# A change to a kernel

A Trainium2 kernel in raw Bass. Each change is traced through the code before it is run; then its result is given, and at the end why.

## The inputs

From the reference program:

~~~python
kernel_name = 'mk_early_fusion_d2_tok_img768_r4_703fcb'
~~~

The reference program's inputs, by name, type and shape:

~~~text
x: float32 [16, 3, 96, 96]
txt: float32 [16, 32, 192]
L0_tok_W: float32 [192, 768]
L0_attn_norm_scale: float32 [192]
L0_attn_norm_bias: float32 [192]
L0_attn_W_attn: float32 [192, 576]
L0_attn_b_attn: float32 [576]
L0_attn_W_proj: float32 [192, 192]
L0_attn_b_proj: float32 [192]
L0_attn_sinks: float32 [12]
L0_attn_rezero: float32 [1]
L0_ffn_Wr: float32 [16, 192]
L0_ffn_W1: float32 [16, 192, 768]
L0_ffn_b1: float32 [16, 768]
L0_ffn_W2: float32 [16, 768, 192]
L0_ffn_b2: float32 [16, 192]
L1_attn_qkv_weight: float32 [576, 192]
L1_attn_qkv_bias: float32 [576]
L1_attn_proj_weight: float32 [192, 192]
L1_attn_proj_bias: float32 [192]
L1_ffn_enc_w: float32 [192, 64]
L1_ffn_enc_b: float32 [64]
L1_ffn_sw_w: float32 [64, 8]
L1_ffn_sw_b: float32 [8]
L1_ffn_w1: float32 [8, 192, 64]
L1_ffn_b1: float32 [8, 64]
L1_ffn_w2: float32 [8, 64, 192]
L1_ffn_b2: float32 [8, 192]
~~~

## The kernel

This version passes the check below. Parts that the changes do not touch are left out, as marked.

~~~python
from contextlib import ExitStack
import concourse.bass as bass
from concourse import mybir
ALU = mybir.AluOpType
ACT = mybir.ActivationFunctionType
F32 = mybir.dt.float32
BF16 = mybir.dt.bfloat16
U32 = mybir.dt.uint32
I32 = mybir.dt.int32
AX_X = mybir.AxisListType.X
P = 128
B = 16
NPATCH = 36
NTXT = 32
T = NPATCH + NTXT
C = 192
C1 = C - P
C2 = C // 2
HEADS = 12
HD = C // HEADS
SLOT = 32
NG = HEADS // 4
PF = 6
TOK = B * T
NT = -(-TOK // P)
TOKP = NT * P
LASTN = TOK - (NT - 1) * P
HALFB = B // 2
HALFC = HALFB * NPATCH
E0, F0 = 16, 768
E1, R1 = 8, 64
FC = F0 // P
RC = E1 * R1 // P
TOPK = 2
S = P
NBLK = (TOPK * TOK + E0 * (S - 1)) // S
NPICK = TOPK * NT
MAXB = -(-TOK // S)
ROUND = 12582912.0
EPS = 1e-5
MASKED = -1.0e30
UPS = [(0, 384), (384, 768), (768, TOK)]
TURNS = [("x", 0), ("x", 1), ("x", 2), ("x", 3), ("x", 4), ("x", 5), ("n", 0), ("x", 6), ("n", 1), ("x", 7), ("n", 2),
         ("x", 8), ("n", 3), ("n", 4), ("n", 5), ("n", 6), ("n", 7), ("n", 8)]
TURN_AT = {turn: pos for pos, turn in enumerate(TURNS)}
TURN_BANK = {("x", 1): 3, ("x", 2): 4, ("n", 8): 3}
def rows_of(i):
    return P if i < NT - 1 else LASTN
def cols_of(i):
    return slice(i * P, i * P + rows_of(i))
def batch_cols(b):
    return slice(b * T, (b + 1) * T)
def last_tile(b):
    return (b * T + T - 1) // P
def pieces(i):
    lo, hi = i * P, i * P + rows_of(i)
# ... lines 57 to 61 left out
        lo = end
    return out
def fusion_kernel(nc, t, out):
    with ExitStack() as ctx:
        def sb(name, shape, dt=F32):
            return ctx.enter_context(nc.sbuf_tensor(name, shape, dt))
        def sem(name):
            return ctx.enter_context(nc.semaphore(name))
        bank = [ctx.enter_context(nc.psum_tensor(f"bank{i}", [P, 512], F32)) for i in range(4)]
        quad = ctx.enter_context(nc.psum_tensor("quad", [P, 4, 512], F32))
        bank += [quad[:, j, :] for j in range(4)]
        ident = sb("ident", [P, P])
# ... lines 74 to 80 left out
        qkv_w0 = [sb(f"qkv_w0_{l}", [P, 3 * C]) for l in range(2)]
# ... lines 82 to 86 left out
        router0, router1 = sb("router0", [P, E0]), sb("router1", [C1, E0])
# ... lines 88 to 95 left out
        XT0, XT1 = sb("XT0", [P, TOKP]), sb("XT1", [C1 + 1, TOKP])
        xn_all = sb("xn_all", [P, NT, C])
        stats = sb("stats", [P, 2, 6])
        mv = sb("mv", [P, 4, NT, 2])
        rs_v, rs_y, rs_t = (sb(x, [P, 4, NT]) for x in ("rs_v", "rs_y", "rs_t"))
        rstd = sb("rstd", [P, 4, NT])
        halfm = sb("halfm", [P, 1])
        rope_a, rope_b = sb("rope_a", [P, 2 * HEADS, HD]), sb("rope_b", [P, 2 * HEADS, HD])
        qks = sb("qks", [P, 2, 2 * HEADS, SLOT])
        qT = sb("qT", [P, NG, TOK])
# ... lines 106 to 114 left out
        encT = sb("encT", [R1 + 1, TOKP])
# ... lines 116 to 160 left out
        ident_in, txt_in, qkv_in, attn_in, late_in = (sem(x) for x in ("ident_in", "txt_in", "qkv_in", "attn_in", "late_in"))
# ... lines 162 to 171 left out
        bn_done, stats_done, rstd_done = ([sem(f"{x}_{kind}") for kind in ("x", "n")] for x in ("bn_done", "stats_done", "rstd_done"))
# ... lines 173 to 187 left out
        ln_rows = nc.dram_tensor("ln_rows", (TOK, C), F32, kind="Internal").ap()
        PADROW = TOPK * TOKP
        y_rows = nc.dram_tensor("y_rows", (PADROW + NBLK * S, C), F32, kind="Internal").ap()
# ... lines 191 to 210 left out
        QKV_IN, ATTN_IN, LATE_IN = 16 * len(qkv_consts), 16 * len(attn_consts), 16 * len(late_consts)
        POOL_FILLS, DVE_FILLS, CONSTS = 8, 8, 3
        LNS = [(0, 4), (4, NT - 1)]
        def tile_no(l, i):
            return NT * l + i + 1
        def batch_no(l, b):
            return B * l + b + 1
        def turn_no(l, turn):
            return len(TURNS) * l + TURN_AT[turn] + 1
        def blk(m, k):
            return 2 * m + k, k % 2, m + k // 2 + 1
        def positive(x):
            return not isinstance(x, int) or x > 0
# ... lines 224 to 247 left out
            def expert_of(j):
                e = sp.value_load(expert_i[0:1, bass.ds(j, 1)], min_val=0, max_val=E0 - 1)
                return bass.ds(e, 1)
# ... lines 251 to 292 left out
        def _(pool):
            nc.gpsimd.memset(zeros[:, :], 0.0).then_inc(pool_filled, 1)
            nc.gpsimd.memset(ones16[:, :], 1.0).then_inc(pool_filled, 1)
            nc.gpsimd.memset(XT0[:, TOK:TOKP], 0.0).then_inc(pool_filled, 1)
            nc.gpsimd.memset(XT1[0:C1, TOK:TOKP], 0.0).then_inc(pool_filled, 1)
            nc.gpsimd.memset(encT[:, :], 1.0).then_inc(pool_filled, 1)
            nc.gpsimd.memset(minus1[:, :], -1.0).then_inc(pool_filled, 1)
            for p in range(2):
                nc.gpsimd.memset(xs1[p][:, :], 1.0).then_inc(pool_filled, 1)
            nc.gpsimd.memset(halfm[:, :], -0.5).then_inc(rs_step, 1)
            pool.wait_ge(rs_step, 1)
            rs_count = [1]
            def rstd_of(phase, i):
                n = rows_of(i)
                v, y, w = (x[0:n, phase, i:i + 1] for x in (rs_v, rs_y, rs_t))
                pool.wait_ge(stats_done[phase % 2], tile_no(phase // 2, i))
                nc.gpsimd.tensor_scalar(v, mv[0:n, phase, i, 1:2], EPS, None, ALU.add).then_inc(rs_step, 1)
                pool.wait_ge(rs_step, rs_count[0] + 1)
                nc.gpsimd.tensor_tensor(y, v, halfm[0:n, :], ALU.pow).then_inc(rs_step, 1)
                pool.wait_ge(rs_step, rs_count[0] + 2)
                nc.gpsimd.tensor_tensor(w, v, y, ALU.mult).then_inc(rs_step, 1)
                pool.wait_ge(rs_step, rs_count[0] + 3)
                nc.gpsimd.tensor_tensor(w, w, y, ALU.mult).then_inc(rs_step, 1)
                pool.wait_ge(rs_step, rs_count[0] + 4)
                nc.gpsimd.tensor_scalar(w, w, -0.5, 1.5, ALU.mult, ALU.add).then_inc(rs_step, 1)
                pool.wait_ge(rs_step, rs_count[0] + 5)
                nc.gpsimd.tensor_tensor(rstd[0:n, phase, i:i + 1], w, y, ALU.mult).then_inc(rstd_done[phase % 2], 1)
                rs_count[0] += 5
            def rope_add(i):
                n = rows_of(i)
                pool.wait_ge(rope_mul, i + 1)
                if i >= 2:
                    pool.wait_ge(kT_ps, i - 1)
                nc.gpsimd.tensor_tensor(qks[0:n, i % 2, :, 0:HD], rope_a[0:n, :, :], rope_b[0:n, :, :],
                                        ALU.add).then_inc(qk_done, 1)
            def add_ln(i):
                n = rows_of(i)
                pool.wait_ge(nx_done, i + 1)
                nc.gpsimd.tensor_tensor(h[0:n, i, :], h[0:n, i, :], xn_all[0:n, i, :], ALU.add).then_inc(hadd_done, 1)
            def attention(l):
                for i in range(4):
                    rstd_of(2 * l, i)
                if l == 0:
                    pool.wait_ge(dve_filled, DVE_FILLS)
                    rope_add(0)
                    rope_add(1)
                for b in range(B):
                    if b % 2 == 1:
                        if l == 0 and (b + 3) // 2 < NT:
                            rope_add((b + 3) // 2)
                        if (b + 1) // 2 + 3 < NT:
                            rstd_of(2 * l, (b + 1) // 2 + 3)
                        if l == 0 and b >= 5:
                            add_ln((b - 5) // 2)
                    elif b >= 4:
                        rstd_of(2 * l + 1, (b - 4) // 2)
                for i in range(6, NT):
                    rstd_of(2 * l + 1, i)
                if l == 0:
                    for i in range(6, NT):
                        add_ln(i)
            pool.wait_ge(txt_in, 32)
            for dst, src in ((XT0, txt0), (XT1, txt1)):
                k = src.shape[0]
                nc.gpsimd.tensor_copy(dst[0:k, 0:TOK].rearrange("c (b t) -> c b t", t=T)[:, :, NPATCH:T],
                                      src[:, :].rearrange("c (b t) -> c b t", t=NTXT)).then_inc(txt_set, 1)
            pool.wait_ge(attn_in, ATTN_IN)
            nc.gpsimd.tensor_copy(kT[:, :, :, T], sinkcol[:, :].unsqueeze(2).to_broadcast([P, NG, B])).then_inc(consts_set, 1)
            attention(0)
            nc.gpsimd.tensor_copy(tri16[:, :], tri_in[:, :]).then_inc(tri_set, 1)
            pool.wait_ge(late_in, LATE_IN)
            nc.gpsimd.tensor_copy(sel16[:, :], sel_in[:, :]).then_inc(sel_set, 1)
# ... lines 365 to 369 left out
            def take_waits():
                nc.gpsimd.tensor_tensor(tick[:, :], tokn[0:1, 0:1], tokn[0:1, 0:1], ALU.add)
# ... lines 372 to 407 left out
        def _(act):
            def keep_turn(l, turn):
                kind, i = turn
                n, src = rows_of(i), bank[TURN_BANK.get(turn, 0)]
                act.wait_ge(turn_ps, turn_no(l, turn))
                if l == 0 and kind == "x":
                    nc.scalar.activation(XT0[:, cols_of(i)], src[:, 0:n], ACT.Identity, bias=ln0[:, 1:2], scale=ln0[:, 0:1])
                    nc.scalar.activation(XT1[0:C1, cols_of(i)], src[0:C1, P:P + n], ACT.Identity, bias=ln1[:, 1:2],
                                         scale=ln1[:, 0:1]).then_inc(turn_sb, 1)
                else:
                    nc.scalar.copy(XT0[:, cols_of(i)], src[:, 0:n])
                    nc.scalar.copy(XT1[0:C1, cols_of(i)], src[0:C1, P:P + n]).then_inc(turn_sb, 1)
            def attention(l):
                KW = T + 1 if l == 0 else T
                def keep_v(b):
                    act.wait_ge(v_ps, batch_no(l, b))
                    if batch_no(l, b) > 3:
                        act.wait_ge(pv_ps, batch_no(l, b) - 3)
                    nc.scalar.copy(vz[0:T, b % 3, :, 0:HD], bank[2][0:T, 0:C].rearrange("p (h d) -> p h d", d=HD)).then_inc(v_sb, 1)
                def keep_qk(i):
                    n = rows_of(i)
                    act.wait_ge(qT_ps, tile_no(l, i))
                    nc.scalar.copy(qT[:, :, cols_of(i)],
                                   bank[2][:, 0:NG * P].rearrange("p (g n) -> p g n", g=NG)[:, :, 0:n]).then_inc(qT_sb, 1)
                    act.wait_ge(kT_ps, tile_no(l, i))
                    src = bank[1][:, 0:NG * P].rearrange("p (g n) -> p g n", g=NG)
                    for b, t0, r0, n in pieces(i):
                        ins = nc.scalar.copy(kT[:, :, b, t0:t0 + n], src[:, :, r0:r0 + n])
                    ins.then_inc(kT_sb, 1)
                def exp(b):
                    act.wait_ge(sT_ps, batch_no(l, b))
                    if batch_no(l, b) > 2:
                        act.wait_ge(pv_ps, batch_no(l, b) - 2)
                    nc.scalar.activation(pT[0:KW, b % 2, :, :, :].rearrange("p j g q -> p j (g q)"), quad[0:KW, :, 0:NG * T],
                                         ACT.Exp, scale=0.25).then_inc(exp_done, 1)
                def keep_pv(b):
                    act.wait_ge(pv_ps, batch_no(l, b))
                    if batch_no(l, b) > 2:
                        act.wait_ge(pvT_ps, batch_no(l, b) - 2)
                    nc.scalar.copy(pvs[:, b % 2, :, :].rearrange("p g q -> p (g q)"), bank[3][:, 0:NG * T]).then_inc(pvs_sb, 1)
                def keep_o(b):
                    act.wait_ge(oT_ps, batch_no(l, b))
                    nc.scalar.copy(oT[0:C2, :, batch_cols(b)],
                                   bank[3][0:C2, 0:2 * T].rearrange("p (k q) -> p k q", k=2)).then_inc(oT_sb, 1)
                for i in range(3):
                    keep_turn(l, ("x", i))
                keep_v(0)
                keep_qk(0)
                for b in range(B):
                    if b + 1 < B:
                        keep_v(b + 1)
                    if b >= 1:
                        keep_pv(b - 1)
                    if b % 2 == 0 and b // 2 + 1 < NT:
                        keep_qk(b // 2 + 1)
                    exp(b)
                    if b >= 1:
                        keep_o(b - 1)
                    if b % 2 == 1 and (b + 1) // 2 + 2 < NT:
                        keep_turn(l, ("x", (b + 1) // 2 + 2))
                    if b % 2 == 0 and b >= 6:
                        keep_turn(l, ("n", (b - 6) // 2))
                keep_turn(l, ("n", 5))
                keep_pv(B - 1)
                keep_turn(l, ("n", 6))
                keep_o(B - 1)
                keep_turn(l, ("n", 7))
                keep_turn(l, ("n", 8))
            act.wait_ge(pool_filled, POOL_FILLS)
            nc.scalar.activation(warm[:, :], ones16[0:1, 0:1], ACT.Exp)
            act.wait_ge(front_ps, 2)
            cols = lambda x: x[:, 0:HALFC].rearrange("c (b t) -> c b t", t=NPATCH)
            tokens = lambda x: x[:, HALFB * T:TOK].rearrange("c (b t) -> c b t", t=T)[:, :, 0:NPATCH]
            nc.scalar.copy(tokens(XT0[:, :]), cols(bank[1][:, :]))
            nc.scalar.copy(tokens(XT1[0:C1, :]), cols(bank[2][C1:P, :])).then_inc(front_sb1, 1)
            for i in range(NT):
                act.wait_ge(hT_ps, i + 1)
                nc.scalar.copy(h[0:rows_of(i), i, :], bank[3 + i % 5][0:rows_of(i), 0:C]).then_inc(h_sb, 1)
            act.wait_ge(qkv_in, QKV_IN)
            act.wait_ge(dve_filled, DVE_FILLS)
            attention(0)
            act.wait_ge(route_step, 2)
            nc.scalar.activation(r1[:, :, :], r1[:, :, :], ACT.Exp).then_inc(route_exp, 1)
            def keep_block(m, k):
                j, p, u = blk(m, k)
                act.wait_ge(xg_ps, j + 1)
                if positive(j - 1):
                    act.wait_ge(hid_ps, 2 * (j - 1))
                nc.scalar.copy(xs0[p][:, :], bank[0][:, 0:S]).then_inc(xs_sb, 1)
                nc.scalar.copy(xs1[p][0:C1, :], bank[0][0:C1, S:2 * S]).then_inc(xs_sb, 1)
            def gelu_block(m, k):
                j, p, u = blk(m, k)
                if positive(j - 1):
                    act.wait_ge(blk_ps, j - 1)
                act.wait_ge(hid_ps, 2 * j + 1)
                nc.scalar.activation(columns[:, p * F0:p * F0 + 4 * S], bank[1 + 2 * p][:, 0:4 * S],
                                     ACT.Gelu).then_inc(hid_sb, 1)
                act.wait_ge(hid_ps, 2 * j + 2)
                nc.scalar.activation(columns[:, p * F0 + 4 * S:(p + 1) * F0], bank[2 + 2 * p][:, 0:2 * S],
                                     ACT.Gelu).then_inc(hid_sb, 1)
# ... lines 508 to 517 left out
            gelu_block(NBLK // 2 - 1, 1)
            nc.scalar.activation(warm[:, :], ones16[0:1, 0:1], ACT.Exp)
            attention(1)
            for g, (lo, hi) in enumerate(UPS):
                act.wait_ge(enc_ps, g + 1)
                nc.scalar.copy(encT[0:R1, lo:hi], bank[5 + g][0:R1, 0:hi - lo]).then_inc(enc_sb, 1)
            act.wait_ge(r1_step, 3)
            nc.scalar.activation(r3[:, :, 0:E1], r1[:, :, 0:E1], ACT.Exp).then_inc(r1_exp, 1)
            for g in range(3):
                act.wait_ge(oneT_ps, g + 1)
                span = slice(g * 3 * P, (g + 1) * 3 * P)
                nc.scalar.activation(oneM16[:, span], bank[5 + g][0:E1, 0:3 * P], ACT.Identity,
                                     bias=minus1[:, 0:1]).then_inc(oneM_sb, 1)
                nc.scalar.copy(oneT[:, span], bank[5 + g][0:E1, 0:3 * P]).then_inc(oneT_sb, 1)
            for g, (lo, hi) in enumerate(UPS):
                for c in range(RC):
                    act.wait_ge(up_ps, g * RC + c + 1)
                    nc.scalar.activation(gm[:, c, lo:hi], bank[4 * (g % 2) + c][:, 0:hi - lo], ACT.Gelu).then_inc(gm_sb, 1)
        @block.vector
        def _(dve):
# ... lines 538 to 550 left out
            def attention(l):
                KW = T + 1 if l == 0 else T
                def first_norm(i):
                    if l:
                        dve.wait_ge(turn_ps, turn_no(0, ("n", i)))
                        dve.wait_ge(ln_stored, 16 * (len(LNS) + 1))
                    normalise(2 * l, i, xn_done)
                def second_norm(i):
                    dve.wait_ge(turn_ps, turn_no(l, ("x", i)))
                    normalise(2 * l + 1, i, nx_done)
                def add_picks(i):
# ... lines 562 to 564 left out
                    for k in range(TOPK):
                        nc.vector.scalar_tensor_tensor(h[0:n, i, :], yk[k][0:n, i, :], gates[0:n, k, i:i + 1], h[0:n, i, :],
                                                       ALU.mult, ALU.add).then_inc(moe_add, 1)
                        dve.wait_ge(moe_add, TOPK * i + k + 1)
                def arrive(i):
                    if l:
                        add_picks(i)
                    else:
                        dve.wait_ge(h_sb, i + 1)
                    row_stats(2 * l, i)
                def rope(i):
                    n = rows_of(i)
                    dve.wait_ge(qk_ps, tile_no(l, i))
                    x = bank[1][0:n, 0:2 * C].rearrange("p (h d) -> p h d", d=HD)
                    if l == 1:
                        dve.wait_ge(kT_ps, tile_no(1, i) - 2)
                        nc.vector.tensor_copy(qks[0:n, i % 2, :, 0:HD], x).then_inc(qk_done, 1)
                        return
                    if i:
                        dve.wait_ge(qk_done, i)
                    nc.vector.tensor_tensor(rope_a[0:n, :, :], x, rope_in[0:n, i, 0, :].unsqueeze(1)
                                            .to_broadcast([n, 2 * HEADS, HD]), ALU.mult)
                    pairs = bank[1][0:n, 0:2 * C].rearrange("p (h i two) -> p h i two", i=HD // 2, two=2)
                    nc.vector.tensor_tensor(
                        rope_b[0:n, :, :].rearrange("p h (i two) -> p h i two", two=2), pairs[:, :, :, ::-1],
                        rope_in[0:n, i, 1, :].rearrange("p (i two) -> p i two", two=2).unsqueeze(1)
                        .to_broadcast([n, 2 * HEADS, HD // 2, 2]), ALU.mult).then_inc(rope_mul, 1)
                def row_max(b):
                    dve.wait_ge(s_ps, batch_no(l, b))
# ... lines 594 to 596 left out
                    nc.vector.tensor_reduce(mslot[:, b % 2, :, :, HD].rearrange("p g j -> p j g"), raw, AX_X,
                                            ALU.max).then_inc(max_done, 1)
                def put_max(b):
                    dve.wait_ge(m_ps, batch_no(l, b))
# ... lines 601 to 615 left out
                def residual(i):
                    n = rows_of(i)
                    y = bank[1 if i == NT - 1 else 2]
                    y = y[0:n, 0:C] if i == NT - 1 else y[0:n, C:2 * C]
                    dve.wait_ge(y_ps, tile_no(l, i))
                    if l == 0:
                        nc.vector.scalar_tensor_tensor(h[0:n, i, :], y, rezero[0:n, 0:1], h[0:n, i, :], ALU.mult,
                                                       ALU.add).then_inc(h_done, 1)
                    else:
                        nc.vector.tensor_tensor(h[0:n, i, :], y, h[0:n, i, :], ALU.add).then_inc(h_done, 1)
                    dve.wait_ge(h_done, tile_no(l, i))
                    row_stats(2 * l + 1, i)
                arrive(0)
                arrive(1)
                first_norm(0)
                arrive(2)
                first_norm(1)
                arrive(3)
                first_norm(2)
                if l == 0:
                    dve.wait_ge(attn_in, ATTN_IN)
                    nc.vector.tensor_copy(ident16[:, :], ident[0:T, 0:T]).then_inc(consts_set, 1)
                    nc.vector.tensor_copy(mask16[:, :], mask_in[:, :]).then_inc(consts_set, 1)
                rope(0)
                rope(1)
                for b in range(B):
                    if b % 2 == 0 and b >= 4:
                        residual((b - 4) // 2)
                    row_max(b)
# ... lines 645 to 712 left out
            def link(ins):
                steps[0] += 1
                ins.then_inc(sort_step, 1)
                dve.wait_ge(sort_step, steps[0])
# ... lines 717 to 802 left out
        def _(pe):
            mm = nc.tensor.matmul
            def product(dst, pairs, last):
                for i, (lhsT, rhs) in enumerate(pairs):
                    ins = mm(dst, lhsT, rhs, start=(i == 0), stop=(i == len(pairs) - 1))
                if last is not None:
                    ins.then_inc(last, 1)
            def keep_warm(n, spare):
                for _ in range(n):
                    mm(bank[spare][:, 0:512], zeros[:, 0:P], zeros[:, :], start=True, stop=True)
            def turn(l, which):
                kind, i = which
                n, dst = rows_of(i), bank[TURN_BANK.get(which, 0)]
                if kind == "x":
                    pe.wait_ge(xn_done, tile_no(l, i))
                else:
                    pe.wait_ge(nx_done, tile_no(l, i))
                if l or TURN_AT[which] > 2:
                    pe.wait_ge(turn_sb, turn_no(l, which) - (1 if TURN_AT[which] > 2 else TURN_AT[which] + 1))
                nc.tensor.transpose(dst[:, 0:n], xn_all[0:n, i, 0:P], ident[0:n, 0:n])
                nc.tensor.transpose(dst[0:C1, P:P + n], xn_all[0:n, i, P:C], ident[0:n, 0:n]).then_inc(turn_ps, 1)
            def attention(l):
                KW = T + 1 if l == 0 else T
                def qk_product(i):
                    n = rows_of(i)
                    pe.wait_ge(turn_sb, turn_no(l, ("x", i)))
                    if tile_no(l, i) > 1:
                        pe.wait_ge(kT_sb, tile_no(l, i) - 1)
                    product(bank[1][0:n, 0:2 * C], [(XT0[:, cols_of(i)], qkv_w0[l][:, 0:2 * C]),
                                                    (XT1[:, cols_of(i)], qkv_w1[l][:, 0:2 * C])], qk_ps)
                def v_product(b):
                    pe.wait_ge(turn_sb, turn_no(l, ("x", last_tile(b))))
                    if batch_no(l, b) > 1:
                        pe.wait_ge(v_sb, batch_no(l, b) - 1)
                        pe.wait_ge(qT_sb, tile_no(l, min(b // 2, NT - 1)) if b else tile_no(l, 0) - 1)
                    if b >= 5:
                        pe.wait_ge(h_done, tile_no(l, (b - 5) // 2))
                    cols = batch_cols(b)
                    product(bank[2][0:T, 0:C], [(XT0[:, cols], qkv_w0[l][:, 2 * C:]), (XT1[:, cols], qkv_w1[l][:, 2 * C:])], v_ps)
                def turn_qk(i, last_v):
                    n = rows_of(i)
                    pe.wait_ge(qk_done, tile_no(l, i))
                    pe.wait_ge(v_sb, batch_no(l, last_v))
                    if i >= 3:
                        pe.wait_ge(h_done, tile_no(l, i - 3))
                    for part, dst, signal in ((0, bank[2], qT_ps), (NG, bank[1], kT_ps)):
                        for g in range(NG):
                            ins = nc.tensor.transpose(dst[:, g * P:g * P + n],
                                                      qks[0:n, i % 2, 4 * (part + g):4 * (part + g) + 4, :]
                                                      .rearrange("p h d -> p (h d)"), ident[0:n, 0:n])
                        ins.then_inc(signal, 1)
                def scores(b):
                    pe.wait_ge(kT_sb, tile_no(l, last_tile(b)))
                    pe.wait_ge(qT_sb, tile_no(l, last_tile(b)))
                    if b:
                        pe.wait_ge(exp_done, batch_no(l, b) - 1)
                    else:
                        pe.wait_ge(turn_sb, turn_no(l, ("x", 2)))
                    if l == 0:
                        for j in range(4):
                            mm(quad[0:T, j, 0:NG * KW], ident16[:, :], mask16[:, :], start=True, stop=False,
                               skip_group_check=True)
                    for g in range(NG):
                        for j in range(4):
                            at = slice(SLOT * j, SLOT * j + SLOT)
                            ins = mm(quad[0:T, j, g * KW:(g + 1) * KW], qT[at, g, batch_cols(b)], kT[at, g, b, 0:KW],
                                     start=(l == 1), stop=True, skip_group_check=True)
                    ins.then_inc(s_ps, 1)
# ... lines 871 to 876 left out
                def mask_T(j):
                    mm(quad[0:KW, j, 0:NG * T].rearrange("p (g q) -> p g q", g=NG), mask16[:, 0:KW],
                       ident16[:, :].unsqueeze(1).to_broadcast([T, NG, T]), start=True, stop=False, skip_group_check=True)
# ... lines 880 to 892 left out
                def weighted(b):
                    pe.wait_ge(exp_done, batch_no(l, b))
                    pe.wait_ge(v_sb, batch_no(l, b))
                    if b:
                        pe.wait_ge(oT_sb, batch_no(l, b) - 1)
                    for g in range(NG):
                        for j in range(4):
                            ins = mm(bank[3][SLOT * j:SLOT * j + SLOT, g * T:(g + 1) * T], vz[0:KW, b % 3, 4 * g + j, :],
                                     pT[0:KW, b % 2, j, g, :], start=True, stop=True, skip_group_check=True)
                    ins.then_inc(pv_ps, 1)
                def turn_pv(b):
                    pe.wait_ge(pvs_sb, batch_no(l, b))
                    for g in range(NG):
                        ins = nc.tensor.transpose(bank[3][0:T, g * P:(g + 1) * P], pvs[:, b % 2, g, :], ident[:, :])
                    ins.then_inc(pvT_ps, 1)
                def turn_o(b):
                    pe.wait_ge(o_done, batch_no(l, b))
                    for k in range(2):
                        ins = nc.tensor.transpose(bank[3][0:C2, k * T:(k + 1) * T], o[:, b % 2, k * C2:(k + 1) * C2],
                                                  ident[0:T, 0:T])
                    ins.then_inc(oT_ps, 1)
                def project(i, last_v):
                    n = rows_of(i)
                    pe.wait_ge(oT_sb, batch_no(l, min(2 * i + 1, B - 1)))
                    pe.wait_ge(v_sb, batch_no(l, last_v))
                    if i == NT - 1:
                        pe.wait_ge(kT_sb, tile_no(l, NT - 1))
                        dst = bank[1][0:n, 0:C]
                    else:
                        pe.wait_ge(qT_sb, tile_no(l, min(i + 2, NT - 1)))
                        if i:
                            pe.wait_ge(h_done, tile_no(l, i - 1))
                        dst = bank[2][0:n, C:2 * C]
                    product(dst, [(oT[:, 0, cols_of(i)], proj_w[l][:, 0, :]),
                                  (oT[0:C2, 1, cols_of(i)], proj_w[l][0:C2, 1, :])], y_ps)
                for i in range(3):
                    turn(l, ("x", i))
                qk_product(0)
                v_product(0)
                turn_qk(0, 0)
                qk_product(1)
                for b in range(B):
                    scores(b)
                    if b + 1 < B:
# ... lines 937 to 956 left out
                            turn(l, ("x", (b + 1) // 2 + 2))
                turn(l, ("n", 5))
                weighted(B - 1)
                turn_pv(B - 1)
                turn(l, ("n", 6))
                turn_o(B - 1)
                project(7, B - 1)
                project(8, B - 1)
            pe.wait_ge(pool_filled, 2)
            keep_warm(10, 7)
            for c in range(PF):
                pe.wait_ge(wtok_in[c // 3], 16)
# ... lines 969 to 979 left out
            pe.wait_ge(txt_set, 2)
            pe.wait_ge(front_sb0, 1)
            pe.wait_ge(pool_filled, POOL_FILLS)
            for i in range(NT):
                n, dst = rows_of(i), bank[3 + i % 5]
                if i == 4:
                    pe.wait_ge(front_sb1, 1)
                if i >= 5:
                    pe.wait_ge(h_sb, i - 4)
                nc.tensor.transpose(dst[0:n, 0:P], XT0[:, cols_of(i)], ident[:, :])
                nc.tensor.transpose(dst[0:n, P:C], XT1[0:C1, cols_of(i)], ident[0:C1, 0:C1]).then_inc(hT_ps, 1)
            pe.wait_ge(h_sb, NT)
            pe.wait_ge(qkv_in, QKV_IN)
            pe.wait_ge(consts_set, CONSTS)
            pe.wait_ge(dve_filled, DVE_FILLS)
            attention(0)
            pe.wait_ge(late_in, LATE_IN)
            pe.wait_ge(exp_done, B)
            def route0(i):
                pe.wait_ge(turn_sb, turn_no(0, ("n", i)))
                cols = slice(i * P, (i + 1) * P)
                product(bank[4][:, i * E0:(i + 1) * E0],
                        [(XT0[:, cols], router0[:, :]), (XT1[0:C1, cols], router1[:, :])], log_ps)
            for i in range(7):
                route0(i)
            turn(0, ("n", 7))
            pe.wait_ge(oT_sb, B)
            turn(0, ("n", 8))
            route0(7)
            route0(8)
            pe.wait_ge(pick_done, 13)
            pe.wait_ge(tri_set, 1)
            picks = picks16[:, :, :].rearrange("p b e -> p (b e)")
# ... lines 1013 to 1035 left out
            def hidden_block(m, k):
                j, p, u = blk(m, k)
                pe.wait_ge(w1_in[p], 32 * u)
                pe.wait_ge(xs_sb, 2 * j + 2)
                if positive(j - 1):
                    pe.wait_ge(hid_sb, 2 * (j - 1))
                for c in range(FC):
                    cols = slice(c * P, (c + 1) * P)
                    product(bank[1 + 2 * p + c // 4][:, (c % 4) * S:(c % 4 + 1) * S],
                            [(w1a[p][:, cols], xs0[p][:, :]), (w1b[p][:, cols], xs1[p][:, :])],
                            hid_ps if c in (3, FC - 1) else None)
            def down_block(m, k):
                j, p, u = blk(m, k)
                pe.wait_ge(w2_in[p], 32 * u)
                pe.wait_ge(hid_sb, 2 * j + 2)
                if positive(j - 1):
                    pe.wait_ge(ys_done, j - 1)
                product(bank[5 + p][:, 0:C], [(hb[p][:, c, :], w2a[p][:, c, :]) for c in range(FC)], blk_ps)
# ... lines 1054 to 1065 left out
            hidden_block(NBLK // 2 - 1, 1)
            down_block(NBLK // 2 - 1, 0)
            down_block(NBLK // 2 - 1, 1)
            keep_warm(50, 7)
            pe.wait_ge(ys_done, NBLK)
            attention(1)
            def encode(g):
                lo, hi = UPS[g]
                pe.wait_ge(turn_sb, turn_no(1, ("n", 3 * g + 2)))
                product(bank[5 + g][0:R1, 0:hi - lo], [(enc_w0[:, :], XT0[:, lo:hi]), (enc_w1[:, :], XT1[:, lo:hi])], enc_ps)
            def route1(g):
                pe.wait_ge(enc_sb, g + 1)
                for i in range(3 * g, 3 * g + 3):
                    product(bank[4][:, i * E1:(i + 1) * E1], [(encT[:, i * P:(i + 1) * P], sw_w[:, :])], log1_ps)
            def up(g):
                lo, hi = UPS[g]
                for c in range(RC):
                    if g == 2:
                        pe.wait_ge(gm_sb, c + 1)
                    dst = bank[4 * (g % 2) + c][:, 0:hi - lo]
                    mm(dst, f1_w0[:, c * P:(c + 1) * P], XT0[:, lo:hi], start=True, stop=False, skip_group_check=True)
                    mm(dst, f1_w1[:, c * P:(c + 1) * P], XT1[:, lo:hi], start=False, stop=False, skip_group_check=True)
            def choose(g):
                lo, hi = UPS[g]
                pe.wait_ge(oneM_sb, g + 1)
                for c in range(RC):
                    mm(bank[4 * (g % 2) + c][:, 0:hi - lo], sel16[:, c * P:(c + 1) * P], oneM16[:, lo:hi], start=False,
                       stop=True, skip_group_check=True).then_inc(up_ps, 1)
            def down(i):
                n = rows_of(i)
                pe.wait_ge(gm_sb, RC * (i // 3 + 1))
                pe.wait_ge(gm_sb, RC + i % 4 + 1)
                if i >= 4:
                    pe.wait_ge(f_done, i - 3)
                product(bank[4 + i % 4][0:n, 0:C], [(gm[:, c, cols_of(i)], f1_w2[:, c, :]) for c in range(RC)]
                        + [(oneT[:, cols_of(i)], f1_b2[:, :])], f_ps)
            pe.wait_ge(exp_done, 2 * B)
            encode(0)
            encode(1)
            turn(1, ("n", 7))
            pe.wait_ge(oT_sb, 2 * B)
            turn(1, ("n", 8))
            route1(0)
            route1(1)
            encode(2)
            route1(2)
            pe.wait_ge(h_done, 2 * NT)
            up(0)
            pe.wait_ge(one_done, 1)
            for g in range(3):
                for i in range(3 * g, 3 * g + 3):
                    ins = nc.tensor.transpose(bank[5 + g][0:E1, (i - 3 * g) * P:(i - 3 * g + 1) * P], one_hot1[:, i, :], ident[:, :])
                ins.then_inc(oneT_ps, 1)
            pe.wait_ge(sel_set, 1)
            choose(0)
            pe.wait_ge(oneT_sb, 3)
            up(1)
            choose(1)
            up(2)
            choose(2)
            for i in range(NT):
                down(i)
def _layout(inputs):
# ... lines 1129 to 1133 left out
    def with_bias(w, b):
        return f(np.concatenate([w, b.reshape(1, -1)]))
    def split_bias(w, b):
        out = np.zeros((2, C2 + 1, C), np.float32)
        out[0, 0:C2], out[1, 0:C2], out[0, C2] = w[0:C2], w[C2:C], b
        return out
# ... lines 1140 to 1168 left out
    d["mask"] = f(np.tile(mask, (1, NG)))
# ... lines 1170 to 1172 left out
    d["tokn"] = f(np.tile(np.arange(1, P + 1, dtype=np.float32).reshape(P, 1) * here, (1, TOPK)))
    d["idxn"] = f(np.arange(NPICK, dtype=np.float32).reshape(1, -1) * np.tile(here, (1, TOPK)))
# ... lines 1175 to 1180 left out
def kernel(**inputs):
# ... lines 1182 to 1187 left out
    for name, a in data.items():
        arrays[f"in_{name}_dram"] = a
        aps[name] = nc.dram_tensor(f"in_{name}_dram", a.shape, _mybir.dt.from_np(a.dtype), kind="ExternalInput").ap()
    out = nc.dram_tensor("out_0_dram", (B, T, C), F32, kind="ExternalOutput").ap()
# ... lines 1192 to 1195 left out
~~~

## The check

Each version is built for the chip and then run in the instruction-level simulator with its race detector on. The run must end, and the outputs must be finite and agree with the reference within bounds. A version can fail by a data race, a semaphore race, a deadlock, NaN or inf, wrong values, a read of memory that it has not written, or a refusal by the build. The simulator fills memory that was never written with NaN and refuses most reads of bytes that still belong to an earlier tile. The race detector takes semaphore waits and drains, with what follows from them, as order. Queue order serves between TensorE's matmuls and transposes, except in the row-tile case below; on another engine it does not order a compute instruction's write after an earlier compute instruction's read, whatever the distance. It also counts as data races, when nothing orders them, two engines on one PSUM bank and 32-partition quadrant, reads included; two matmuls from different row tiles of one tiling mode into one bank and quadrant; and two Pool instructions in which different Q7 cores both read or both write the same 16 partitions, the cores being counted from each operand's start partition. A wait on an engine's compute instruction covers its earlier compute instructions. Most reads of SBUF or PSUM bytes last written under another tensor's name are refused, padding included.

## Change 1, to the kernel above

~~~diff
--- before.py
+++ after.py
@@ -43,6 +43,8 @@
 TURNS = [("x", 0), ("x", 1), ("x", 2), ("x", 3), ("x", 4), ("x", 5), ("n", 0), ("x", 6), ("n", 1), ("x", 7), ("n", 2),
          ("x", 8), ("n", 3), ("n", 4), ("n", 5), ("n", 6), ("n", 7), ("n", 8)]
 TURN_AT = {turn: pos for pos, turn in enumerate(TURNS)}
+H_BANK = [3, 4, 6, 3, 4, 6, 6, 6, 6]
+QK_BANK = {1: 5}
 TURN_BANK = {("x", 1): 3, ("x", 2): 4, ("n", 8): 3}
 def rows_of(i):
     return P if i < NT - 1 else LASTN
@@ -99,7 +101,7 @@
         mv = sb("mv", [P, 4, NT, 2])
         rs_v, rs_y, rs_t = (sb(x, [P, 4, NT]) for x in ("rs_v", "rs_y", "rs_t"))
         rstd = sb("rstd", [P, 4, NT])
-        halfm = sb("halfm", [P, 1])
+        halfm = sb("halfm", [P, 2])
         rope_a, rope_b = sb("rope_a", [P, 2 * HEADS, HD]), sb("rope_b", [P, 2 * HEADS, HD])
         qks = sb("qks", [P, 2, 2 * HEADS, SLOT])
         qT = sb("qT", [P, NG, TOK])
@@ -302,13 +304,13 @@
             nc.gpsimd.memset(halfm[:, :], -0.5).then_inc(rs_step, 1)
             pool.wait_ge(rs_step, 1)
             rs_count = [1]
-            def rstd_of(phase, i):
-                n = rows_of(i)
-                v, y, w = (x[0:n, phase, i:i + 1] for x in (rs_v, rs_y, rs_t))
-                pool.wait_ge(stats_done[phase % 2], tile_no(phase // 2, i))
-                nc.gpsimd.tensor_scalar(v, mv[0:n, phase, i, 1:2], EPS, None, ALU.add).then_inc(rs_step, 1)
+            def rstd_of(phase, lo, hi):
+                n, cols = rows_of(hi - 1), slice(lo, hi)
+                v, y, w = (x[0:n, phase, cols] for x in (rs_v, rs_y, rs_t))
+                pool.wait_ge(stats_done[phase % 2], tile_no(phase // 2, hi - 1))
+                nc.gpsimd.tensor_scalar(v, mv[0:n, phase, cols, 1], EPS, None, ALU.add).then_inc(rs_step, 1)
                 pool.wait_ge(rs_step, rs_count[0] + 1)
-                nc.gpsimd.tensor_tensor(y, v, halfm[0:n, :], ALU.pow).then_inc(rs_step, 1)
+                nc.gpsimd.tensor_tensor(y, v, halfm[0:n, 0:hi - lo], ALU.pow).then_inc(rs_step, 1)
                 pool.wait_ge(rs_step, rs_count[0] + 2)
                 nc.gpsimd.tensor_tensor(w, v, y, ALU.mult).then_inc(rs_step, 1)
                 pool.wait_ge(rs_step, rs_count[0] + 3)
@@ -316,7 +318,7 @@
                 pool.wait_ge(rs_step, rs_count[0] + 4)
                 nc.gpsimd.tensor_scalar(w, w, -0.5, 1.5, ALU.mult, ALU.add).then_inc(rs_step, 1)
                 pool.wait_ge(rs_step, rs_count[0] + 5)
-                nc.gpsimd.tensor_tensor(rstd[0:n, phase, i:i + 1], w, y, ALU.mult).then_inc(rstd_done[phase % 2], 1)
+                nc.gpsimd.tensor_tensor(rstd[0:n, phase, cols], w, y, ALU.mult).then_inc(rstd_done[phase % 2], hi - lo)
                 rs_count[0] += 5
             def rope_add(i):
                 n = rows_of(i)
@@ -330,24 +332,25 @@
                 pool.wait_ge(nx_done, i + 1)
                 nc.gpsimd.tensor_tensor(h[0:n, i, :], h[0:n, i, :], xn_all[0:n, i, :], ALU.add).then_inc(hadd_done, 1)
             def attention(l):
-                for i in range(4):
-                    rstd_of(2 * l, i)
+                rstd_of(2 * l, 0, 1)
+                rstd_of(2 * l, 1, 3)
                 if l == 0:
                     pool.wait_ge(dve_filled, DVE_FILLS)
                     rope_add(0)
                     rope_add(1)
+                rstd_of(2 * l, 3, 4)
                 for b in range(B):
                     if b % 2 == 1:
                         if l == 0 and (b + 3) // 2 < NT:
                             rope_add((b + 3) // 2)
                         if (b + 1) // 2 + 3 < NT:
-                            rstd_of(2 * l, (b + 1) // 2 + 3)
+                            rstd_of(2 * l, (b + 1) // 2 + 3, (b + 1) // 2 + 4)
                         if l == 0 and b >= 5:
                             add_ln((b - 5) // 2)
                     elif b >= 4:
-                        rstd_of(2 * l + 1, (b - 4) // 2)
+                        rstd_of(2 * l + 1, (b - 4) // 2, (b - 4) // 2 + 1)
                 for i in range(6, NT):
-                    rstd_of(2 * l + 1, i)
+                    rstd_of(2 * l + 1, i, i + 1)
                 if l == 0:
                     for i in range(6, NT):
                         add_ln(i)
@@ -417,6 +420,14 @@
                 else:
                     nc.scalar.copy(XT0[:, cols_of(i)], src[:, 0:n])
                     nc.scalar.copy(XT1[0:C1, cols_of(i)], src[0:C1, P:P + n]).then_inc(turn_sb, 1)
+            def keep_code(g):
+                lo, hi = UPS[g]
+                act.wait_ge(enc_ps, g + 1)
+                nc.scalar.copy(encT[0:R1, lo:hi], bank[5 + g][0:R1, 0:hi - lo]).then_inc(enc_sb, 1)
+            def keep_h(tiles):
+                for i in tiles:
+                    act.wait_ge(hT_ps, i + 1)
+                    nc.scalar.copy(h[0:rows_of(i), i, :], bank[H_BANK[i]][0:rows_of(i), 0:C]).then_inc(h_sb, 1)
             def attention(l):
                 KW = T + 1 if l == 0 else T
                 def keep_v(b):
@@ -449,9 +460,17 @@
                     act.wait_ge(oT_ps, batch_no(l, b))
                     nc.scalar.copy(oT[0:C2, :, batch_cols(b)],
                                    bank[3][0:C2, 0:2 * T].rearrange("p (k q) -> p k q", k=2)).then_inc(oT_sb, 1)
-                for i in range(3):
-                    keep_turn(l, ("x", i))
+                if l == 0:
+                    keep_h(range(0, 3))
+                    act.wait_ge(qkv_in, QKV_IN)
+                keep_turn(l, ("x", 0))
+                if l == 0:
+                    keep_h(range(3, 5))
                 keep_v(0)
+                keep_turn(l, ("x", 1))
+                keep_turn(l, ("x", 2))
+                if l == 0:
+                    keep_h(range(5, NT))
                 keep_qk(0)
                 for b in range(B):
                     if b + 1 < B:
@@ -469,8 +488,12 @@
                         keep_turn(l, ("n", (b - 6) // 2))
                 keep_turn(l, ("n", 5))
                 keep_pv(B - 1)
+                if l:
+                    keep_code(0)
                 keep_turn(l, ("n", 6))
                 keep_o(B - 1)
+                if l:
+                    keep_code(1)
                 keep_turn(l, ("n", 7))
                 keep_turn(l, ("n", 8))
             act.wait_ge(pool_filled, POOL_FILLS)
@@ -480,10 +503,6 @@
             tokens = lambda x: x[:, HALFB * T:TOK].rearrange("c (b t) -> c b t", t=T)[:, :, 0:NPATCH]
             nc.scalar.copy(tokens(XT0[:, :]), cols(bank[1][:, :]))
             nc.scalar.copy(tokens(XT1[0:C1, :]), cols(bank[2][C1:P, :])).then_inc(front_sb1, 1)
-            for i in range(NT):
-                act.wait_ge(hT_ps, i + 1)
-                nc.scalar.copy(h[0:rows_of(i), i, :], bank[3 + i % 5][0:rows_of(i), 0:C]).then_inc(h_sb, 1)
-            act.wait_ge(qkv_in, QKV_IN)
             act.wait_ge(dve_filled, DVE_FILLS)
             attention(0)
             act.wait_ge(route_step, 2)
@@ -518,9 +537,7 @@
             gelu_block(NBLK // 2 - 1, 1)
             nc.scalar.activation(warm[:, :], ones16[0:1, 0:1], ACT.Exp)
             attention(1)
-            for g, (lo, hi) in enumerate(UPS):
-                act.wait_ge(enc_ps, g + 1)
-                nc.scalar.copy(encT[0:R1, lo:hi], bank[5 + g][0:R1, 0:hi - lo]).then_inc(enc_sb, 1)
+            keep_code(2)
             act.wait_ge(r1_step, 3)
             nc.scalar.activation(r3[:, :, 0:E1], r1[:, :, 0:E1], ACT.Exp).then_inc(r1_exp, 1)
             for g in range(3):
@@ -575,7 +592,8 @@
                 def rope(i):
                     n = rows_of(i)
                     dve.wait_ge(qk_ps, tile_no(l, i))
-                    x = bank[1][0:n, 0:2 * C].rearrange("p (h d) -> p h d", d=HD)
+                    src = bank[QK_BANK.get(i, 1)][0:n, 0:2 * C]
+                    x = src.rearrange("p (h d) -> p h d", d=HD)
                     if l == 1:
                         dve.wait_ge(kT_ps, tile_no(1, i) - 2)
                         nc.vector.tensor_copy(qks[0:n, i % 2, :, 0:HD], x).then_inc(qk_done, 1)
@@ -584,7 +602,7 @@
                         dve.wait_ge(qk_done, i)
                     nc.vector.tensor_tensor(rope_a[0:n, :, :], x, rope_in[0:n, i, 0, :].unsqueeze(1)
                                             .to_broadcast([n, 2 * HEADS, HD]), ALU.mult)
-                    pairs = bank[1][0:n, 0:2 * C].rearrange("p (h i two) -> p h i two", i=HD // 2, two=2)
+                    pairs = src.rearrange("p (h i two) -> p h i two", i=HD // 2, two=2)
                     nc.vector.tensor_tensor(
                         rope_b[0:n, :, :].rearrange("p h (i two) -> p h i two", two=2), pairs[:, :, :, ::-1],
                         rope_in[0:n, i, 1, :].rearrange("p (i two) -> p i two", two=2).unsqueeze(1)
@@ -629,15 +647,15 @@
                 arrive(1)
                 first_norm(0)
                 arrive(2)
-                first_norm(1)
-                arrive(3)
-                first_norm(2)
                 if l == 0:
                     dve.wait_ge(attn_in, ATTN_IN)
                     nc.vector.tensor_copy(ident16[:, :], ident[0:T, 0:T]).then_inc(consts_set, 1)
                     nc.vector.tensor_copy(mask16[:, :], mask_in[:, :]).then_inc(consts_set, 1)
+                first_norm(1)
+                first_norm(2)
                 rope(0)
                 rope(1)
+                arrive(3)
                 for b in range(B):
                     if b % 2 == 0 and b >= 4:
                         residual((b - 4) // 2)
@@ -819,16 +837,27 @@
                     pe.wait_ge(nx_done, tile_no(l, i))
                 if l or TURN_AT[which] > 2:
                     pe.wait_ge(turn_sb, turn_no(l, which) - (1 if TURN_AT[which] > 2 else TURN_AT[which] + 1))
+                if l == 0 and which in (("x", 1), ("x", 2)):
+                    pe.wait_ge(h_sb, 5)
                 nc.tensor.transpose(dst[:, 0:n], xn_all[0:n, i, 0:P], ident[0:n, 0:n])
                 nc.tensor.transpose(dst[0:C1, P:P + n], xn_all[0:n, i, P:C], ident[0:n, 0:n]).then_inc(turn_ps, 1)
-            def attention(l):
+            def turn_h(tiles):
+                for i in tiles:
+                    n, dst = rows_of(i), bank[H_BANK[i]]
+                    if i == 4:
+                        pe.wait_ge(front_sb1, 1)
+                    if H_BANK[i] in H_BANK[:i]:
+                        pe.wait_ge(h_sb, max(k for k in range(i) if H_BANK[k] == H_BANK[i]) + 1)
+                    nc.tensor.transpose(dst[0:n, 0:P], XT0[:, cols_of(i)], ident[:, :])
+                    nc.tensor.transpose(dst[0:n, P:C], XT1[0:C1, cols_of(i)], ident[0:C1, 0:C1]).then_inc(hT_ps, 1)
+            def attention(l, fill):
                 KW = T + 1 if l == 0 else T
                 def qk_product(i):
                     n = rows_of(i)
                     pe.wait_ge(turn_sb, turn_no(l, ("x", i)))
-                    if tile_no(l, i) > 1:
+                    if tile_no(l, i) > 1 and i not in QK_BANK:
                         pe.wait_ge(kT_sb, tile_no(l, i) - 1)
-                    product(bank[1][0:n, 0:2 * C], [(XT0[:, cols_of(i)], qkv_w0[l][:, 0:2 * C]),
+                    product(bank[QK_BANK.get(i, 1)][0:n, 0:2 * C], [(XT0[:, cols_of(i)], qkv_w0[l][:, 0:2 * C]),
                                                     (XT1[:, cols_of(i)], qkv_w1[l][:, 0:2 * C])], qk_ps)
                 def v_product(b):
                     pe.wait_ge(turn_sb, turn_no(l, ("x", last_tile(b))))
@@ -858,6 +887,12 @@
                         pe.wait_ge(exp_done, batch_no(l, b) - 1)
                     else:
                         pe.wait_ge(turn_sb, turn_no(l, ("x", 2)))
+                        if l == 0:
+                            pe.wait_ge(h_sb, NT)
+                            pe.wait_ge(consts_set, CONSTS)
+                            pe.wait_ge(rope_mul, 2)
+                        else:
+                            pe.wait_ge(qk_done, tile_no(1, 1))
                     if l == 0:
                         for j in range(4):
                             mm(quad[0:T, j, 0:NG * KW], ident16[:, :], mask16[:, :], start=True, stop=False,
@@ -925,12 +960,25 @@
                         dst = bank[2][0:n, C:2 * C]
                     product(dst, [(oT[:, 0, cols_of(i)], proj_w[l][:, 0, :]),
                                   (oT[0:C2, 1, cols_of(i)], proj_w[l][0:C2, 1, :])], y_ps)
-                for i in range(3):
-                    turn(l, ("x", i))
+                if l == 0:
+                    turn_h(range(0, 3))
+                    keep_warm(9, 7)
+                    pe.wait_ge(qkv_in, QKV_IN)
+                turn(l, ("x", 0))
+                if l == 0:
+                    turn_h(range(3, 5))
+                keep_warm(2, 7)
                 qk_product(0)
                 v_product(0)
+                turn(l, ("x", 1))
+                turn(l, ("x", 2))
+                qk_product(1)
+                if l == 0:
+                    turn_h(range(5, NT))
+                else:
+                    keep_warm(1, 7)
                 turn_qk(0, 0)
-                qk_product(1)
+                keep_warm(4, 7)
                 for b in range(B):
                     scores(b)
                     if b + 1 < B:
@@ -957,11 +1005,18 @@
                             turn(l, ("x", (b + 1) // 2 + 2))
                 turn(l, ("n", 5))
                 weighted(B - 1)
+                fill[0]()
                 turn_pv(B - 1)
+                fill[1]()
                 turn(l, ("n", 6))
                 turn_o(B - 1)
+                fill[2]()
                 project(7, B - 1)
                 project(8, B - 1)
+                fill[3]()
+                turn(l, ("n", 7))
+                pe.wait_ge(oT_sb, batch_no(l, B - 1))
+                turn(l, ("n", 8))
             pe.wait_ge(pool_filled, 2)
             keep_warm(10, 7)
             for c in range(PF):
@@ -980,33 +1035,16 @@
             pe.wait_ge(txt_set, 2)
             pe.wait_ge(front_sb0, 1)
             pe.wait_ge(pool_filled, POOL_FILLS)
-            for i in range(NT):
-                n, dst = rows_of(i), bank[3 + i % 5]
-                if i == 4:
-                    pe.wait_ge(front_sb1, 1)
-                if i >= 5:
-                    pe.wait_ge(h_sb, i - 4)
-                nc.tensor.transpose(dst[0:n, 0:P], XT0[:, cols_of(i)], ident[:, :])
-                nc.tensor.transpose(dst[0:n, P:C], XT1[0:C1, cols_of(i)], ident[0:C1, 0:C1]).then_inc(hT_ps, 1)
-            pe.wait_ge(h_sb, NT)
-            pe.wait_ge(qkv_in, QKV_IN)
-            pe.wait_ge(consts_set, CONSTS)
             pe.wait_ge(dve_filled, DVE_FILLS)
-            attention(0)
-            pe.wait_ge(late_in, LATE_IN)
-            pe.wait_ge(exp_done, B)
-            def route0(i):
-                pe.wait_ge(turn_sb, turn_no(0, ("n", i)))
-                cols = slice(i * P, (i + 1) * P)
-                product(bank[4][:, i * E0:(i + 1) * E0],
-                        [(XT0[:, cols], router0[:, :]), (XT1[0:C1, cols], router1[:, :])], log_ps)
-            for i in range(7):
-                route0(i)
-            turn(0, ("n", 7))
-            pe.wait_ge(oT_sb, B)
-            turn(0, ("n", 8))
-            route0(7)
-            route0(8)
+            def route0(tiles):
+                pe.wait_ge(late_in, LATE_IN)
+                for i in tiles:
+                    pe.wait_ge(turn_sb, turn_no(0, ("n", i)))
+                    cols = slice(i * P, (i + 1) * P)
+                    product(bank[4][:, i * E0:(i + 1) * E0],
+                            [(XT0[:, cols], router0[:, :]), (XT1[0:C1, cols], router1[:, :])], log_ps)
+            attention(0, [lambda: route0(range(0, 4)), lambda: route0(range(4, 6)), lambda: None, lambda: route0(range(6, 7))])
+            route0(range(7, NT))
             pe.wait_ge(pick_done, 13)
             pe.wait_ge(tri_set, 1)
             picks = picks16[:, :, :].rearrange("p b e -> p (b e)")
@@ -1066,9 +1104,8 @@
             hidden_block(NBLK // 2 - 1, 1)
             down_block(NBLK // 2 - 1, 0)
             down_block(NBLK // 2 - 1, 1)
-            keep_warm(50, 7)
+            keep_warm(52, 7)
             pe.wait_ge(ys_done, NBLK)
-            attention(1)
             def encode(g):
                 lo, hi = UPS[g]
                 pe.wait_ge(turn_sb, turn_no(1, ("n", 3 * g + 2)))
@@ -1077,9 +1114,9 @@
                 pe.wait_ge(enc_sb, g + 1)
                 for i in range(3 * g, 3 * g + 3):
                     product(bank[4][:, i * E1:(i + 1) * E1], [(encT[:, i * P:(i + 1) * P], sw_w[:, :])], log1_ps)
-            def up(g):
+            def up(g, chunks):
                 lo, hi = UPS[g]
-                for c in range(RC):
+                for c in chunks:
                     if g == 2:
                         pe.wait_ge(gm_sb, c + 1)
                     dst = bank[4 * (g % 2) + c][:, 0:hi - lo]
@@ -1091,6 +1128,12 @@
                 for c in range(RC):
                     mm(bank[4 * (g % 2) + c][:, 0:hi - lo], sel16[:, c * P:(c + 1) * P], oneM16[:, lo:hi], start=False,
                        stop=True, skip_group_check=True).then_inc(up_ps, 1)
+            def middle_up():
+                route1(1)
+                keep_warm(3, 7)
+                pe.wait_ge(h_done, 2 * NT)
+                up(0, (1, 2))
+            attention(1, [lambda: encode(0), lambda: encode(1), lambda: route1(0), middle_up])
             def down(i):
                 n = rows_of(i)
                 pe.wait_ge(gm_sb, RC * (i // 3 + 1))
@@ -1099,18 +1142,12 @@
                     pe.wait_ge(f_done, i - 3)
                 product(bank[4 + i % 4][0:n, 0:C], [(gm[:, c, cols_of(i)], f1_w2[:, c, :]) for c in range(RC)]
                         + [(oneT[:, cols_of(i)], f1_b2[:, :])], f_ps)
-            pe.wait_ge(exp_done, 2 * B)
-            encode(0)
-            encode(1)
-            turn(1, ("n", 7))
-            pe.wait_ge(oT_sb, 2 * B)
-            turn(1, ("n", 8))
-            route1(0)
-            route1(1)
+            pe.wait_ge(turn_sb, turn_no(1, ("n", 8)))
             encode(2)
+            up(0, (0,))
             route1(2)
-            pe.wait_ge(h_done, 2 * NT)
-            up(0)
+            up(0, (3,))
+            keep_warm(3, 7)
             pe.wait_ge(one_done, 1)
             for g in range(3):
                 for i in range(3 * g, 3 * g + 3):
@@ -1119,9 +1156,9 @@
             pe.wait_ge(sel_set, 1)
             choose(0)
             pe.wait_ge(oneT_sb, 3)
-            up(1)
+            up(1, range(RC))
             choose(1)
-            up(2)
+            up(2, range(RC))
             choose(2)
             for i in range(NT):
                 down(i)
~~~

### Trace

1. Inventory, in diff order.
- Tables: `H_BANK`, `QK_BANK = {1: 5}`; `halfm` widened to [P, 2].
- Pool: `rstd_of(phase, lo, hi)` handles a column range and increments `rstd_done` by `hi - lo`; the calls are regrouped.
- ACT: new `keep_code` (banks 5 to 7, `encT`) and `keep_h` (banks 3, 4, 6), interleaved with the turns; the old loops leave.
- DVE: `rope(1)` reads bank 5; `arrive(3)` follows `rope(1)`; constant copies move up.
- PE: new `turn_h`; `qk_product(1)` goes to bank 5; new waits in `turn` and `scores(0)`; fills in the attention tail; `route0`, `encode`, `route1` and `up` move; `keep_warm` calls use bank 7.

2. Does the two-column `rstd_of(0, 1, 3)` work? It waits `stats_done` >= 3, then reads `mv[0:128, 0, 1:3, 1]`, shape [128, 2]. `halfm[0:n, 0:2]` matches, and `memset(halfm[:, :])` fills both columns, with `rs_step` waited first. Every intermediate has two columns. Range calls wider than one never include tile 8, so n = 128. `rstd_done` goes 1, 3, 4, and a threshold of 2 is met by the step to 3, when both columns are written. `then_inc` takes a count. The Trainium skill speaks of compute semaphores incrementing by 1, but it gives no refusal of 2; this leaves a small risk.

3. Is there a deadlock in the l = 0 start? PE: h0, h1, h2 into banks 3, 4, 6; warm; `qkv_in`; x0 needs `xn_done` 1. DVE needs h_sb 2 for `arrive(1)` before `first_norm(0)`; ACT `keep_h(range(0, 3))` supplies it before its own `qkv_in`. PE h3 waits h_sb 1, h4 waits front_sb1 and h_sb 2. ACT then does x0, h3, h4, v0. PE does qk0, v0 (turn_sb 1), then x1 with xn_done 2 and h_sb 5. DVE reaches `first_norm(2)` with `arrive(2)` already done and Pool's stats wait of 3 met. x2, qk1 (turn_sb 2) follow, then h5 (h_sb 3), h6 (h_sb 6), h7 (7), h8 (8). ACT takes x1, x2, then h5 to h8, then qk(0). This runs through.

4. Can Pool and DVE block on rope? `rope_add(0)` needs rope_mul 1, from qk_ps 1. `rope(1)` needs qk_done 1 and qk_ps 2; qk1 precedes h5 on PE. Then `arrive(3)` needs h_sb 4, long met, and Pool's `rstd_of(0, 3, 4)` comes after `rope_add(1)`. No cycle. At l = 1, `rope(1)` waits kT_ps >= 9, already met after the first layer.

5. Is bank 3, 4 or 6 overwritten before its reader finishes? x1 and x2 write banks 3 and 4 after h_sb 5, which covers ACT's reads of h0, h1, h3, h4. h5 in bank 6 waits h_sb 3. `scores(0)` writes the quad (banks 4 to 7) only after turn_sb for x2, h_sb 9 and rope_mul 2. Bank 5's DVE reads are both covered, since rope_mul is on the later instruction. At l = 1 qk_done 11 covers the bank 5 copy.

6. `qk_product(1)` no longer waits kT_sb; does `turn_qk(1)` overwrite bank 1 under `keep_qk(0)`? Before it comes `scores(0)`, which waits kT_sb and qT_sb for tile 0 on the same queue. That orders ACT's read of bank 1 and bank 2 ahead. `qk_product(2)` still waits kT_sb 2. `turn_qk(0)` writes bank 1 after qk_done 1, which follows rope_mul 1 and so DVE's read.

7. Front banks and XT. Bank 0 gets x0 after front_sb0; the part of the front that fills bank 0 is left out, but ACT's half uses banks 1 and 2 and raises front_sb1, waited at h4 before qk0 and v0. XT0 columns written by `keep_turn` x0 were read by h0 before turn_ps 1; x1 and x2 likewise. h5 to h8 read columns 640 on, while ACT writes 128 to 383. x3 is issued only within the loop. These byte ranges are disjoint.

8. Waits removed from the PE prologue: h_sb NT and CONSTS moved to `scores(0)`. `ident16`, `mask16` and the sink column of kT are first read there, among the printed reads. Pool's write of `kT[:, :, :, T]` is now unordered with `keep_qk(0)`, yet that writes t0 to t0+n <= 68 only, never index 68. dve_filled now precedes the h transposes; the fills themselves are left out, and the old PE also needed them before attention could progress.

9. Tail at l = 0. `route0(0..3)` writes bank 4 after `weighted(15)`, whose exp_done wait covers ACT's quad read. It waits late_in and turn_sb for n0 to n3. `route0(4, 5)` needs n5, which ACT does before `keep_pv(15)`; `route0(6)` needs n6, done after it. log_ps increments keep their tile order. The late loads' issuing code is left out; no printed line ties it to the tail.

10. Tail at l = 1.
- PE: n5, weighted, encode(0) in bank 5, pv, encode(1) in bank 6, n6, o, route1(0), projects, route1(1), h_done 18, up(0) chunks 1 and 2, n7, n8.
- ACT: n5, pv, code 0, n6, o, code 1, n7, n8, code 2.
- Each PE wait has its ACT producer reachable: enc_sb 2 needs only enc_ps 2 and turn_o. h_done 18 needs y_ps 18, from project(8), already issued; of the turns, `second_norm` waits only for x turns, and its order around the last residual is left out.

11. Open groups in banks 1 and 2: after h_done 18 the DVE readers of both are done. n7 goes to bank 0, n8 to bank 3 and encode(2) to bank 7, so no start=True touches 1 or 2 before `choose(0)`. Chunks 0 and 3 follow turn_sb for n8, which covers banks 0 and 3. `encode(0)` and `up(0)` read XT columns 0 to 383, stable after n2.

12. Are the `keep_warm` writes to bank 7 safe? In `middle_up` the exp(15) read is over through `weighted(15)`. The later three follow `route1(2)`, which waited enc_sb 3, so ACT's read of bank 7 by `keep_code(2)` has ended. At l = 1's start bank 7 has no printed reader. Warm matmuls are full 128-row operations, not row tiles of the scores' mode.

13. Replaced waits: exp_done B and 2B are covered by `weighted(15)`; oT_sb B and 2B remain through `batch_no(l, B - 1)` before n8. `encode`, `route1` and `up` are defined before `attention(1, ...)` is called.

14. The riskiest new access is bank 5 for `qk_product(1)` with the later quad overwrite; `pe.wait_ge(rope_mul, 2)` and `pe.wait_ge(qk_done, tile_no(1, 1))` close it. No fault was found; the residue is in left-out DVE tail lines and the increment of 2. The forecast is a pass.

Verdict before the run: it passes the check (chance of passing: 83 in 100).

### Result

The version passed the check. It also gave the right result on a Trainium2 chip.

## Why change 1 passed

A near version failed with a data race:

~~~text
PsumBankConflict: PSUM bank conflict (core 0): PE WRITE(bank3) and the earlier Activation READ(bank3) both use PSUM bank 3, partitions 0-31, and nothing orders them: the earlier instruction is Activation instruction #9 and engine PE is only synchronized with Activation instructions through #8.
Prior Instruction I-1100 : ACT TensorCopy wait:S[hT_ps]>=4 out=[dt.float32@h_set+576:[[1728, 128], [1, 192]]] in=[dt.float32@bank3_set:[[512, 128], [1, 192]]]  update:S[h_sb]++1
[cut]
~~~

From that version to this one:

~~~diff
--- before.py
+++ after.py
@@ -838,4 +838,6 @@
                 if l or TURN_AT[which] > 2:
                     pe.wait_ge(turn_sb, turn_no(l, which) - (1 if TURN_AT[which] > 2 else TURN_AT[which] + 1))
+                if l == 0 and which in (("x", 1), ("x", 2)):
+                    pe.wait_ge(h_sb, 5)
                 nc.tensor.transpose(dst[:, 0:n], xn_all[0:n, i, 0:P], ident[0:n, 0:n])
                 nc.tensor.transpose(dst[0:C1, P:P + n], xn_all[0:n, i, P:C], ident[0:n, 0:n]).then_inc(turn_ps, 1)
~~~

The easiest place to break is the reuse of banks 3 and 4 at the start of layer 0. `H_BANK` puts tile 3 in bank 3 and tile 4 in bank 4, while `TURN_BANK` sends turns x1 and x2 to those same banks. PE meets no other wait that covers ACT's copies of tiles 3 and 4. `v_product(0)` waits only for the x0 turn, which ACT finishes before `keep_h(range(3, 5))`. `xn_done` 2 rests on `arrive(2)`, so on `h_sb` 3. The `turn_sb` wait in `turn` is skipped for x1 and x2 when l is 0. The added `pe.wait_ge(h_sb, 5)` covers both copies.

The near version lacks only that wait. Its message names ACT's copy that waited `hT_ps` >= 4 and wrote h at offset 576 = 3 * 192, which is tile 3. By the printed ACT order, instruction #8 is the second x0 copy and #9 is this one. The PE write is not identified; likely it is the x1 transpose. The kernel before the change was protected by `pe.wait_ge(h_sb, NT)` ahead of attention.

The deciding rule, from the check and the message, is that two engines on one PSUM bank and quadrant need an order. The Trainium skill calls such an overlap a hardware collision error.

The trace in hindsight. The forecast was right. Step 5 decided it: x1 and x2 write banks 3 and 4 only after `h_sb` 5. Step 14 ranked bank 5 as riskiest, but the near run broke at bank 3, already closed in step 5.

Step 8 is false where it says the Pool write is "now unordered with `keep_qk(0)`". Pool issues the sink copy before `rope_add(0)`; that raises `qk_done` 1, PE waits for it before `kT_ps` 1, and ACT waits for that. The disjoint index 68 holds too.

Step 6 places `turn_qk(1)` after `scores(0)` through left-out loop lines; steps 7, 8, 9 and 10 also touch unseen lines. The result settles the doubts on the `rstd_done` increment of 2 and the DVE tail.

To carry over. When PSUM evacuations are interleaved with later writes and a blanket wait is removed, check for each reused bank that what the writer waits for covers the last reader itself, not only an earlier instruction of that reader's engine.
